# A change to a kernel

A Trainium2 kernel in raw Bass. Each change is traced through the code before it is run; then its result is given, and at the end why.

## The inputs

From the reference program:

~~~python
kernel_name = 'mk_adj_preln_d2_adj_r2_b6896c'
_drawn_inputs = setup_inputs
def setup_inputs(seed: int=0):
    np.random.seed(seed)
    _w = jnp.asarray
    def _rec_inputs():
        import jax
        import jax.numpy as jnp
        _gk = jax.random.key(seed)
        x = -0.000929 + 1 * jax.random.normal(jax.random.fold_in(_gk, 1), (4096, 128), jnp.float32)
        _a = jax.random.bernoulli(jax.random.fold_in(_gk, 2), 0.000976562, (4096, 4096))
        _af = _a.astype(jnp.float32)
        adj = _af
        return (x, adj)
    x, adj = _rec_inputs()
    def _L0_gnn_setup():
        import jax, jax.numpy as jnp
        import numpy as np
        N, IN_DIM, OUT_DIM, HEADS = (2048, 128, 128, 4)
        D_K = OUT_DIM // HEADS
        NEG_SLOPE = 0.2
        key = jax.random.key(seed)
        k1, k2, k3, k4, k5 = jax.random.split(key, 5)
        H = jax.random.normal(k1, (N, IN_DIM), dtype=jnp.float32)
        A = jax.random.randint(k2, (N, N), 0, 2).astype(jnp.float32)
        W = jax.random.normal(k3, (OUT_DIM, IN_DIM), dtype=jnp.float32) * (1.0 / np.sqrt(IN_DIM))
        a_l = jax.random.normal(k4, (HEADS, D_K), dtype=jnp.float32) * 0.1
        a_r = jax.random.normal(k5, (HEADS, D_K), dtype=jnp.float32) * 0.1
        return {'H': H, 'A': A, 'W': W, 'a_l': a_l, 'a_r': a_r}
    _L0_gnn_all = _L0_gnn_setup()
    _L0_gnn_in = {k: v for k, v in _L0_gnn_all.items() if k in ('W', 'a_l', 'a_r')}
    del _L0_gnn_all
    def _L1_gnn_setup():
        import jax, jax.numpy as jnp
        import numpy as np
        N, IN_FEAT, OUT_FEAT, H = (2048, 128, 128, 8)
        D = OUT_FEAT // H
        ADJ_DENSITY = 0.05
        key = jax.random.key(seed)
        kx, kw, kb, ka, kadj = jax.random.split(key, 5)
        x = jax.random.normal(kx, (N, IN_FEAT), dtype=jnp.float32)
        W = jax.random.normal(kw, (OUT_FEAT, IN_FEAT), dtype=jnp.float32) * (1.0 / np.sqrt(IN_FEAT))
        b = jax.random.normal(kb, (OUT_FEAT,), dtype=jnp.float32) * 0.01
        a = jax.random.normal(ka, (H, 2 * D), dtype=jnp.float32)
        adj_matrix = jax.random.bernoulli(kadj, ADJ_DENSITY, (N, N)).astype(jnp.float32)
        return {'x': x, 'W': W, 'b': b, 'a': a, 'adj_matrix': adj_matrix}
    _L1_gnn_all = _L1_gnn_setup()
    _L1_gnn_in = {k: v for k, v in _L1_gnn_all.items() if k in ('W', 'b', 'a')}
    del _L1_gnn_all
    return {'x': x, 'adj': adj, 'L0_gnn_W': _L0_gnn_in['W'], 'L0_gnn_a_l': _L0_gnn_in['a_l'], 'L0_gnn_a_r': _L0_gnn_in['a_r'], 'L1_gnn_W': _L1_gnn_in['W'], 'L1_gnn_b': _L1_gnn_in['b'], 'L1_gnn_a': _L1_gnn_in['a']}
def setup_inputs(seed=0):
    import zlib
    import numpy as np
    out = dict(_drawn_inputs(seed))
    spreads = {}
    factors = {'L0_gnn_a_l': 3.053, 'L1_gnn_b': 6.495}
    for name, (base, spread) in spreads.items():
        noise = np.random.default_rng([zlib.crc32(name.encode()), seed]).standard_normal(out[name].shape)
        drawn = base * np.exp(spread * noise) if base else spread * noise
        out[name] = jnp.asarray(drawn.astype(out[name].dtype))
    for name, factor in factors.items():
        out[name] = (out[name] * factor).astype(out[name].dtype)
    return out
~~~

## The kernel

This version passes the check below. Parts that the changes do not touch are left out, as marked.

~~~python
from contextlib import ExitStack
import concourse.bass as bass
from concourse import mybir
F32 = mybir.dt.float32
U32 = mybir.dt.uint32
I32 = mybir.dt.int32
BF16 = mybir.dt.bfloat16
ALU = mybir.AluOpType
ACT = mybir.ActivationFunctionType
AX_X = mybir.AxisListType.X
P = 128
N = 4096
D = 128
T = N // P
H0, H1 = 4, 8
D0, D1 = D // H0, D // H1
S0, S1 = D + 4 * H0, D + 4 * H1
SM = S1
SLOPE = 0.2
EPS = 1e-5
BIG = 1e30
# ... lines 22 to 27 stand in the diff
    m = Memory()
    def sb(name, shape, dt=F32):
        return ctx.enter_context(nc.sbuf_tensor(name, shape, dt))
    m.ident = sb("ident", [P, P])
    m.ones = sb("ones", [P, P])
    m.head0 = sb("head0", [P, H0])
    m.head1 = sb("head1", [P, H1])
    m.w_in = sb("w_in", [P, 2, D])
    m.a_in = sb("a_in", [P, 5])
    m.spread0 = sb("spread0", [P, 4 * H0])
    m.spread1 = sb("spread1", [P, 4 * H1])
    m.weights0 = sb("weights0", [P, S0])
    m.weights1 = sb("weights1", [P, S1])
    m.bias_row = sb("bias_row", [1, S1])
    m.eps = sb("eps", [P, 1])
    m.x_sb = sb("x_sb", [P, T, D])
    m.table = sb("table", [P, T, SM])
    m.stats = sb("stats", [P, T, 6])
    m.mean_var = sb("mean_var", [P, T, 2])
# ... lines 47 to 53 stand in the diff
        return ctx.enter_context(nc.semaphore(name))
    w_loaded, shapes, folded, on_pe, evacuated = (
        sem("w_loaded"), sem("shapes"), sem("folded"), sem("on_pe"), sem("evacuated"))
    with nc.Block() as block:
        @block.sync
        def _(sp):
            sp.dma_start(m.w_in[:, 0, :], W0[:, :]).then_inc(w_loaded, 16)
            sp.dma_start(m.w_in[:, 1, :], W1[:, :]).then_inc(w_loaded, 16)
            sp.dma_start(m.a_in[:, 0:1], ar.rearrange("h (d o) -> (h d) o", o=1)).then_inc(w_loaded, 16)
            sp.dma_start(m.a_in[:, 1:2], al.rearrange("h (d o) -> (h d) o", o=1)).then_inc(w_loaded, 16)
            sp.dma_start(m.a_in[:, 4:5], b1.rearrange("(d o) -> d o", o=1)).then_inc(w_loaded, 16)
            for half, col in ((1, 2), (0, 3)):
                for h in range(H1):
                    sp.dma_start(m.a_in[h * D1:(h + 1) * D1, col:col + 1],
                                 a1[h, half * D1:(half + 1) * D1].rearrange("(d o) -> d o", o=1)).then_inc(w_loaded, 16)
        @block.gpsimd
        def _(pool):
            pool.memset(m.ident[:, :], 0.0).then_inc(shapes, 1)
            pool.memset(m.ones[:, :], 1.0).then_inc(shapes, 1)
            pool.memset(m.head0[:, :], 1.0).then_inc(shapes, 1)
            pool.memset(m.head1[:, :], 1.0).then_inc(shapes, 1)
            pool.memset(m.eps[:, :], EPS).then_inc(shapes, 1)
            pool.wait_ge(shapes, 5)
            pool.affine_select(out=m.ident[:, :], in_=m.ident[:, :], compare_op=ALU.not_equal, fill=1.0,
                               base=0, pattern=[[-1, P]], channel_multiplier=1).then_inc(shapes, 1)
            for mask, heads, d in ((m.head0, H0, D0), (m.head1, H1, D1)):
                pool.affine_select(out=mask[:, :], in_=mask[:, :], compare_op=ALU.is_ge, fill=0.0,
                                   base=0, pattern=[[-d, heads]], channel_multiplier=1).then_inc(shapes, 1)
            pool.wait_ge(shapes, 8)
            for mask, heads, d in ((m.head0, H0, D0), (m.head1, H1, D1)):
                pool.affine_select(out=mask[:, :], in_=mask[:, :], compare_op=ALU.is_ge, fill=0.0,
                                   base=d - 1, pattern=[[d, heads]], channel_multiplier=-1).then_inc(shapes, 1)
        @block.vector
        def _(dve):
            dve.wait_ge(w_loaded, (5 + 2 * H1) * 16)
            dve.wait_ge(shapes, 10)
            for k in range(2):
                dve.tensor_scalar(m.spread0[:, 2 * k * H0:(2 * k + 1) * H0], m.head0[:, :], m.a_in[:, k:k + 1], None,
                                  ALU.mult).then_inc(folded, 1)
                dve.tensor_scalar(m.spread1[:, 2 * k * H1:(2 * k + 1) * H1], m.head1[:, :], m.a_in[:, 2 + k:3 + k],
                                  None, ALU.mult).then_inc(folded, 1)
            dve.wait_ge(folded, 4)
            for k in range(2):
                for sp_, h in ((m.spread0, H0), (m.spread1, H1)):
                    dve.tensor_scalar(sp_[:, (2 * k + 1) * h:(2 * k + 2) * h], sp_[:, 2 * k * h:(2 * k + 1) * h],
                                      SLOPE, None, ALU.mult).then_inc(folded, 1)
# ... lines 100 to 108 left out
        def _(pe):
            pe.wait_ge(w_loaded, (5 + 2 * H1) * 16)
            pe.wait_ge(shapes, 10)
            pe.transpose(m.psum[0][:, 0:D], m.w_in[:, 0, :], m.ident[:, :]).then_inc(on_pe, 1)
            pe.transpose(m.psum[1][:, 0:D], m.w_in[:, 1, :], m.ident[:, :]).then_inc(on_pe, 1)
            pe.wait_ge(folded, 8)
            pe.matmul(m.psum[2][:, 0:4 * H0], m.w_in[:, 0, :], m.spread0[:, :], start=True, stop=True).then_inc(on_pe, 1)
            pe.matmul(m.psum[3][:, 0:4 * H1], m.w_in[:, 1, :], m.spread1[:, :], start=True, stop=True).then_inc(on_pe, 1)
            pe.matmul(m.psum[4][0:1, 0:D], m.a_in[:, 4:5], m.ident[:, :], start=True, stop=True).then_inc(on_pe, 1)
            pe.matmul(m.psum[5][0:1, 0:4 * H1], m.a_in[:, 4:5], m.spread1[:, :], start=True, stop=True).then_inc(on_pe, 1)
def load_x(nc, ctx, m, x, tag):
    x_loaded = ctx.enter_context(nc.semaphore("x_loaded" + tag))
    with nc.Block() as block:
        @block.sync
        def _(sp):
            sp.dma_start(m.x_sb[:, :, :], x.rearrange("(t p) d -> p t d", p=P)).then_inc(x_loaded, 16)
            sp.wait_ge(x_loaded, 16)
def transform(nc, ctx, m, layer, tag):
    weights, cols = (m.weights0, S0) if layer == 0 else (m.weights1, S1)
    def sem(name):
        return ctx.enter_context(nc.semaphore(name + tag))
    stats_done, var_done, root_done, rstd_done, norm_done, turned, relu_done, product_done, stored = (
# ... lines 131 to 193 left out
def attend_any(nc, ctx, m, layer, adj, g, tag):
    heads, dh = (H0, D0) if layer == 0 else (H1, D1)
    def sem(name):
        return ctx.enter_context(nc.semaphore(name + tag))
    diag_done, spread_done, row_done, a_loaded, chain, shifted, exp_done, turned, turn_copied, summed, normed = (
        sem("diag_done"), sem("spread_done"), sem("row_done"), sem("a_loaded"), sem("chain"), sem("shifted"),
        sem("exp_done"), sem("turned"), sem("turn_copied"), sem("summed"), sem("normed"))
    STEPS = 7 if layer == 0 else 5
    with nc.Block() as block:
        @block.sync
        def _(sp):
            sp.dma_start(g.adj[:, :], adj[0:P, :]).then_inc(a_loaded, 16)
            with sp.Fori(1, heads * T) as k:
                sp.wait_ge(shifted, k)
                sp.dma_start(g.adj[:, :], adj[bass.ds((k % T) * P, P), :]).then_inc(a_loaded, 16)
# ... lines 209 to 220 left out
                    def step(ins):
                        ins.then_inc(chain, 1)
                        at[0] += 1
                        dve.wait_ge(chain, k * STEPS + at[0])
# ... lines 225 to 254 left out
        def _(act):
            with act.Fori(0, heads) as h:
                for c in range(NCH):
                    act.wait_ge(spread_done, h * NCH + c + 1)
                    act.activation(g.row[:, c * CHUNK:(c + 1) * CHUNK], m.psum[2][:, :], ACT.Copy).then_inc(row_done, 1)
                with act.Fori(0, T) as i:
                    k = h * T + i
                    act.wait_ge(shifted, k + 1)
                    act.activation(g.e[:, :], g.e[:, :], ACT.Exp, bias=g.top[:, 1:2],
                                   accum_out=g.top[:, 2:3]).then_inc(exp_done, 1)
        @block.tensor
        def _(pe):
            with pe.Fori(0, heads) as h:
                for c in range(NCH):
                    pe.wait_ge(diag_done, h * NCH + c + 1)
                    if c:
                        pe.wait_ge(row_done, h * NCH + c)
                    pe.matmul(m.psum[2][:, :], m.ones[:, :], g.diag[:, :, :], start=True, stop=True).then_inc(spread_done, 1)
                with pe.Fori(0, T) as i:
                    k = h * T + i
                    def turn(c):
                        if c >= 2:
                            pe.wait_ge(turn_copied, k * NCH + c - 1)
                        for b in range(BPC):
                            last = pe.transpose(m.psum[c % 2][:, b * P:(b + 1) * P],
                                                g.e[:, c * CHUNK + b * P:c * CHUNK + (b + 1) * P], m.ident[:, :])
                        last.then_inc(turned, 1)
                    pe.wait_ge(exp_done, k + 1)
                    turn(0)
                    for c in range(NCH):
                        if c + 1 < NCH:
                            turn(c + 1)
                        pe.wait_ge(turn_copied, k * NCH + c + 1)
                        for b in range(BPC):
                            blk = c * BPC + b
                            last = pe.matmul(m.psum[3][:, 0:dh], g.p_t[:, c % 2, b * P:(b + 1) * P],
                                             m.table[:, blk, bass.ds(h * dh, dh)], start=blk == 0, stop=blk == T - 1)
                        last.then_inc(summed, 1)
def finish_any(nc, ctx, m, layer, out, g, tag):
    def sem(name):
        return ctx.enter_context(nc.semaphore(name + tag))
    low, exp_done, high, added, written = sem("low"), sem("exp_done"), sem("high"), sem("added"), sem("written")
    flat = g.att[:, :, :].rearrange("p t d -> p (t d)")
    x_flat = m.x_sb[:, :, :].rearrange("p t d -> p (t d)")
    with nc.Block() as block:
        @block.vector
        def _(dve):
            if layer == 0:
                dve.tensor_scalar(g.e[:, :], flat, 0.0, None, ALU.min).then_inc(low, 1)
                dve.tensor_scalar(flat, flat, 0.0, -1.0, ALU.max, ALU.add).then_inc(high, 1)
                dve.wait_ge(high, 1)
                dve.wait_ge(exp_done, 1)
                dve.tensor_tensor(flat, flat, g.e[:, :], ALU.add).then_inc(high, 1)
                dve.wait_ge(high, 2)
            dve.tensor_tensor(x_flat, x_flat, flat, ALU.add).then_inc(added, 1)
        @block.scalar
        def _(act):
            if layer == 0:
                act.wait_ge(low, 1)
                act.activation(g.e[:, :], g.e[:, :], ACT.Exp).then_inc(exp_done, 1)
        @block.sync
        def _(sp):
            if layer == 1:
# ... lines 318 to 331 stand in the diff
    load_x(nc, ctx, m, x, "_any")
    for layer in range(2):
        transform(nc, ctx, m, layer, f"_nodes{layer}")
        attend_any(nc, ctx, m, layer, adj, g, f"_any{layer}")
        finish_any(nc, ctx, m, layer, out, g, f"_end{layer}")
def build(nc, x, adj, W0, al, ar, W1, b1, a1, out):
# ... lines 338 to 344 stand in the diff
    import numpy as _np
    import concourse.bacc as _bacc
    from concourse import mybir as _mybir
    from concourse.bass_utils import run_bass_kernel_spmd as _run
    nc = _bacc.Bacc("TRN2", target_bir_lowering=False, num_devices=1)
    arrays, args = {}, []
    for name in _INS:
        a = _np.ascontiguousarray(inputs[name])
        arrays[f"in_{name}_dram"] = a
        args.append(nc.dram_tensor(f"in_{name}_dram", a.shape, _mybir.dt.from_np(a.dtype), kind="ExternalInput").ap())
    for i, (shape, dtype) in enumerate(_OUTS):
        dt = _mybir.dt.from_np(_np.dtype(dtype))
        args.append(nc.dram_tensor(f"out_{i}_dram", shape, dt, kind="ExternalOutput").ap())
    build(nc, *args)
    r = _run(nc, [arrays], core_ids=[0])
    return r.results[0]["out_0_dram"]
~~~

## The check

Each version is built for the chip and then run in the instruction-level simulator with its race detector on. The run must end, and the outputs must be finite and agree with the reference within bounds. A version can fail by a data race, a semaphore race, a deadlock, NaN or inf, wrong values, a read of memory that it has not written, or a refusal by the build. The simulator fills memory that was never written with NaN and refuses most reads of bytes that still belong to an earlier tile.

## Change 1, to the kernel above

~~~diff
--- before.py
+++ after.py
@@ -22,6 +22,17 @@
 CHUNK = 512
 NCH = N // CHUNK
 BPC = CHUNK // P
+SEG = 1024
+NSEG = N // SEG
+FOUND = 8
+CAND = NSEG * FOUND
+K = 16
+EC = 5
+E = EC * P
+G0, G1 = D + 2 * H0, D + 2 * H1
+V0, V1 = D + H0, D + H1
+HIT = float(N)
+DEN_MAX = 1e30
 class Memory:
     pass
 def allocate(nc, ctx):
@@ -47,7 +58,8 @@
     m.rstd = sb("rstd", [P, T])
     m.normed = sb("normed", [P, 2, D])
     m.h_t = sb("h_t", [P, 2, P])
-    m.psum = [ctx.enter_context(nc.psum_tensor(f"bank{b}", [P, CHUNK], F32)) for b in range(8)]
+    m.psum_all = ctx.enter_context(nc.psum_tensor("psum_all", [P, 8 * CHUNK], F32))
+    m.psum = [m.psum_all[:, b * CHUNK:(b + 1) * CHUNK] for b in range(8)]
     return m
 def prepare(nc, ctx, m, W0, al, ar, W1, b1, a1):
     def sem(name):
@@ -318,14 +330,582 @@
                 sp.wait_ge(added, 1)
                 sp.dma_start(out.rearrange("(t p) d -> p t d", p=P), m.x_sb[:, :, :]).then_inc(written, 16)
                 sp.wait_ge(written, 16)
-def any_path(nc, ctx, m, x, adj, out):
+def allocate_sparse(nc, ctx):
+    f = Memory()
+    def sb(name, shape, dt=F32):
+        return ctx.enter_context(nc.sbuf_tensor(name, shape, dt))
+    f.adj = sb("adj_rows", [P, 3, N])
+    f.sign = sb("sign", [P, 2, N], BF16)
+    f.hit = sb("hit", [P, P], BF16)
+    f.ones_b = sb("ones_b", [64, P], BF16)
+    f.column = sb("column", [64, N], BF16)
+    f.before = sb("before", [P, P])
+    f.edge_no = sb("edge_no", [P, E])
+    f.my_edge = sb("my_edge", [P, EC, K])
+    f.slot_no = sb("slot_no", [P, K])
+    f.self_key = sb("self_key", [P, T])
+    f.ints = sb("ints", [P, E], I32)
+    f.sign_sum = sb("sign_sum", [P, T, 2])
+    f.cand = sb("cand", [P, 2, CAND])
+    f.last_found = sb("last_found", [P, T, NSEG])
+    f.rest = sb("rest", [P, CAND])
+    f.scrap = sb("scrap", [P, CAND])
+    f.scrap2 = sb("scrap2", [P, K])
+    f.degree = sb("degree", [P, T])
+    f.first = sb("first", [P, T])
+    f.end = sb("end", [P, T])
+    f.has_self = sb("has_self", [P, T])
+    f.rows = sb("rows", [P, 2 * K + 2 * H0])
+    f.row_scores = sb("row_scores", [P, T, 2 * H0])
+    f.self_sum = sb("self_sum", [P, T, 2 * H0])
+    f.ahead = sb("ahead", [P, 2, E])
+    f.member = sb("member", [P, 2, E])
+    f.member_t = sb("member_t", [P, 2, EC, P])
+    f.is_slot = sb("is_slot", [P, EC, K])
+    f.slot_val = sb("slot_val", [P, EC, K])
+    f.key = sb("key", [P, EC])
+    f.index = sb("index", [P, T, EC], U32)
+    f.edge_row = sb("edge_row", [P, 2, EC, 2 * H1])
+    f.gathered = sb("gathered", [P, 2, EC, G1])
+    f.pair = sb("pair", [P, EC, 2 * H1])
+    f.logit = sb("logit", [P, EC, H1])
+    f.value = sb("value", [P, 2, EC, V1])
+    f.sums = sb("sums", [P, T * V1])
+    f.den = sb("den", [P, T, H1])
+    f.total = sb("total", [P, D])
+    f.self_w = sb("self_w", [P, T])
+    f.full = sb("full", [P, 8])
+    f.full_sum = sb("full_sum", [P, 1])
+    f.flag = sb("flag", [1, 1], I32)
+    f.t0 = nc.dram_tensor("node_table0", (N, G0), F32).ap()
+    f.t1 = nc.dram_tensor("node_table1", (N, G1), F32).ap()
+    return f
+def one(i):
+    return bass.ds(i, 1)
+def sparse_constants(nc, ctx, m, f):
+    def sem(name):
+        return ctx.enter_context(nc.semaphore(name))
+    filled, copied = sem("filled"), sem("copied")
+    wide = f.adj[:, 0, :].bitcast(I32)
+    with nc.Block() as block:
+        @block.gpsimd
+        def _(pool):
+            pool.memset(f.hit[:, :], 0.0).then_inc(filled, 1)
+            pool.memset(f.ones_b[:, :], 1.0).then_inc(filled, 1)
+            pool.memset(f.before[:, :], 1.0).then_inc(filled, 1)
+            pool.iota(f.ints[:, :], [[1, E]], base=0, channel_multiplier=0).then_inc(filled, 1)
+            pool.iota(wide[0:1, :], [[64, N // 64], [0, 64]], base=0, channel_multiplier=0).then_inc(filled, 1)
+            pool.wait_ge(filled, 5)
+            pool.iota(wide[32:33, :], [[0, N // 64], [1, 64]], base=0, channel_multiplier=0).then_inc(filled, 1)
+            pool.wait_ge(filled, 6)
+            pool.iota(f.adj[:, 1, 0:EC * K].bitcast(I32), [[P, EC], [0, K]], base=0, channel_multiplier=1).then_inc(filled, 1)
+            pool.iota(f.adj[:, 2, 0:T].bitcast(I32), [[P, T]], base=N, channel_multiplier=1).then_inc(filled, 1)
+            pool.wait_ge(filled, 8)
+            pool.affine_select(out=f.hit[:, :], in_=f.hit[:, :], compare_op=ALU.not_equal, fill=HIT,
+                               base=0, pattern=[[-1, P]], channel_multiplier=1).then_inc(filled, 1)
+            pool.affine_select(out=f.before[:, :], in_=f.before[:, :], compare_op=ALU.is_gt, fill=0.0,
+                               base=0, pattern=[[1, P]], channel_multiplier=-1).then_inc(filled, 1)
+        @block.vector
+        def _(dve):
+            dve.memset(f.column[:, :], 0.0).then_inc(copied, 1)
+            dve.wait_ge(filled, 10)
+            dve.wait_ge(copied, 1)
+            dve.tensor_copy(f.column[0:1, :], wide[0:1, :]).then_inc(copied, 1)
+            dve.tensor_copy(f.column[32:33, :], wide[32:33, :]).then_inc(copied, 1)
+            dve.tensor_copy(f.edge_no[:, :], f.ints[:, :]).then_inc(copied, 1)
+            dve.tensor_copy(f.slot_no[:, :], f.ints[:, 0:K]).then_inc(copied, 1)
+            dve.tensor_copy(f.my_edge[:, :, :], f.adj[:, 1, 0:EC * K].bitcast(I32).rearrange("p (c k) -> p c k", c=EC)).then_inc(copied, 1)
+            dve.tensor_copy(f.self_key[:, :], f.adj[:, 2, 0:T].bitcast(I32)).then_inc(copied, 1)
+            dve.wait_ge(copied, 7)
+def publish(nc, ctx, m, f, layer):
+    def sem(name):
+        return ctx.enter_context(nc.semaphore(f"{name}_publish{layer}"))
+    sent, made, summed, folded = sem("sent"), sem("made"), sem("summed"), sem("folded")
+    dest, cols = (f.t0, G0) if layer == 0 else (f.t1, G1)
+    with nc.Block() as block:
+        @block.sync
+        def _(sp):
+            sp.dma_start(dest.rearrange("(t p) c -> p t c", p=P), m.table[:, :, 0:cols]).then_inc(sent, 16)
+            sp.wait_ge(sent, 16)
+        if layer == 0:
+            @block.vector
+            def _(dve):
+                dve.tensor_tensor(f.self_sum[:, :, :], m.table[:, :, D:D + 2 * H0], m.table[:, :, D + 2 * H0:S0],
+                                  ALU.add).then_inc(made, 1)
+                dve.wait_ge(made, 1)
+                dve.tensor_tensor(f.self_sum[:, :, 0:H0], f.self_sum[:, :, 0:H0], f.self_sum[:, :, H0:2 * H0],
+                                  ALU.max).then_inc(made, 1)
+                dve.wait_ge(made, 2)
+                for half in range(2):
+                    dve.tensor_tensor(f.row_scores[:, :, half * H0:(half + 1) * H0],
+                                      m.table[:, :, D + (2 + half) * H0:D + (3 + half) * H0],
+                                      f.self_sum[:, :, 0:H0], ALU.subtract).then_inc(made, 1)
+                dve.wait_ge(made, 4)
+        else:
+            @block.tensor
+            def _(pe):
+                for c in range(NCH):
+                    last = pe.matmul(m.psum[0][:, :], m.ones[:, :], m.table[:, c * BPC:(c + 1) * BPC, 0:D],
+                                     start=c == 0, stop=c == NCH - 1)
+                last.then_inc(summed, 1)
+            @block.vector
+            def _(dve):
+                dve.wait_ge(summed, 1)
+                dve.reduce_sum(f.total[:, :], m.psum[0][:, :].rearrange("p (b d) -> p d b", b=BPC), AX_X).then_inc(folded, 1)
+                dve.wait_ge(folded, 1)
+def find_and_attend0(nc, ctx, m, f, adj):
+    def sem(name):
+        return ctx.enter_context(nc.semaphore(name))
+    a_loaded = [sem("a_loaded0"), sem("a_loaded1")]
+    signed, keyed, searched = sem("signed"), sem("keyed"), sem("searched")
+    counted, ranked, placed, bounded, ahead_done = (
+        sem("counted"), sem("ranked"), sem("placed"), sem("bounded"), sem("ahead_done"))
+    member_done, spread, turned, member_t_done = sem("member_done"), sem("spread"), sem("turned_edges"), sem("member_t_done")
+    picking, indexed, row_copied = sem("picking"), sem("indexed"), sem("row_copied")
+    gathered = [sem("gathered0"), sem("gathered1")]
+    paired, logits_done, weighed, valued, summed, stored = (
+        sem("paired"), sem("logits_done"), sem("weighed"), sem("valued"), sem("summed"), sem("sums_stored"))
+    kept = sem("kept")
+    key_bank = [m.psum_all[:, 0:SEG], m.psum_all[:, SEG:2 * SEG]]
+    place_ps = m.psum[4][:, 0:1]
+    spread_ps = m.psum[5][:, 0:EC * 40].rearrange("p (c k) -> p c k", c=EC)
+    turn_ps, turn_last_ps = m.psum[6], m.psum[4][:, P:2 * P]
+    sum_ps = m.psum[7][:, 0:V0]
+    W = 2 * K + 2 * H0
+    ACC = EC * 16
+    def steps(engine, step):
+        for i in range(4):
+            step(i, i % 2, i // 2, i < T, i >= 1, i >= 3)
+        with engine.Fori(2, T // 2 - 1) as j:
+            for u in range(2):
+                step(2 * j + u, u, j, True, True, True)
+        for i in range(T - 2, T + 3):
+            step(i, i % 2, i // 2, i < T, i - 1 < T, True)
+    def past(i, n):
+        return not isinstance(i, int) or i >= n
+    with nc.Block() as block:
+        @block.sync
+        def _(sp):
+            def load(i, u):
+                sp.dma_start(f.adj[:, u, :], adj[bass.ds(i * P, P), :]).then_inc(a_loaded[u], 16)
+            load(0, 0)
+            load(1, 1)
+            with sp.Fori(1, T // 2) as j:
+                for u in range(2):
+                    sp.wait_ge(signed, 2 * (2 * j + u - 1))
+                    load(2 * j + u, u)
+        @block.scalar
+        def _(act):
+            def sign(i, u, j, half):
+                if half == 0:
+                    act.wait_ge(a_loaded[u], 16 * j + 16)
+                    if past(i, 2):
+                        act.wait_ge(keyed, NSEG * (i - 1))
+                cols = slice(half * N // 2, (half + 1) * N // 2)
+                act.activation(f.sign[:, u, cols], f.adj[:, u, cols], ACT.Sign,
+                               accum_out=f.sign_sum[:, one(i), half:half + 1]).then_inc(signed, 1)
+            def step(i, u, j, search, pack, attend):
+                more = not isinstance(i, int) or i + 1 < T
+                v = 1 - u
+                if attend:
+                    act.wait_ge(logits_done, i - 2)
+                    if past(i, 5):
+                        act.wait_ge(summed, i - 4)
+                    act.activation(f.value[:, v, :, D:V0], f.logit[:, :, 0:H0], ACT.Exp).then_inc(weighed, 1)
+                if more:
+                    sign(i + 1, v, j + u, 0)
+                if pack:
+                    act.wait_ge(bounded, 2 * i)
+                    if past(i, 3):
+                        act.wait_ge(member_done, i - 2)
+                    act.activation(f.ahead[:, v, :], f.edge_no[:, :], ACT.Relu, scale=-1.0,
+                                   bias=f.first[:, one(i - 1)]).then_inc(ahead_done, 1)
+                if more:
+                    sign(i + 1, v, j + u, 1)
+                if attend:
+                    act.wait_ge(summed, i - 2)
+                    act.activation(f.sums[:, bass.ds((i - 3) * V0, V0)], sum_ps, ACT.Copy).then_inc(stored, 1)
+                if pack:
+                    act.wait_ge(turned, i)
+                    if past(i, 3):
+                        act.wait_ge(summed, i - 2)
+                    act.activation(f.member_t[:, v, 0:4, :], turn_ps, ACT.Copy).then_inc(member_t_done, 1)
+                    act.activation(f.member_t[:, v, 4, :], turn_last_ps, ACT.Copy).then_inc(member_t_done, 1)
+            sign(0, 0, 0, 0)
+            sign(0, 0, 0, 1)
+            steps(act, step)
+        @block.tensor
+        def _(pe):
+            def keys(i, u, seg):
+                pe.wait_ge(signed, 2 * i + 1 + seg // 2)
+                if past(i, 1) or seg >= 2:
+                    pe.wait_ge(searched, NSEG * i + seg - 1)
+                for b in range(2):
+                    cols = slice(seg * SEG + b * CHUNK, seg * SEG + (b + 1) * CHUNK)
+                    out_ps = key_bank[seg % 2][:, b * CHUNK:(b + 1) * CHUNK]
+                    pe.matmul(out_ps, f.hit[:, :], f.sign[:, u, cols], start=True, stop=False)
+                    last = pe.matmul(out_ps, f.ones_b[:, :], f.column[:, cols], start=False, stop=True)
+                last.then_inc(keyed, 1)
+            def step(i, u, j, search, pack, attend):
+                v = 1 - u
+                if search:
+                    keys(i, u, 0)
+                    keys(i, u, 1)
+                if pack:
+                    pe.wait_ge(counted, i)
+                    if past(i, 2):
+                        pe.wait_ge(bounded, 2 * (i - 1))
+                        pe.wait_ge(member_t_done, 2 * (i - 1))
+                    pe.matmul(place_ps, f.before[:, :], f.degree[:, one(i - 1)], start=True, stop=True).then_inc(placed, 1)
+                if search:
+                    keys(i, u, 2)
+                    keys(i, u, 3)
+                if attend:
+                    pe.wait_ge(valued, i - 2)
+                    pe.wait_ge(weighed, i - 2)
+                    pe.wait_ge(member_t_done, 2 * (i - 2))
+                    if past(i, 4):
+                        pe.wait_ge(stored, i - 3)
+                    for c in range(EC):
+                        last = pe.matmul(sum_ps, f.member_t[:, v, c, :], f.value[:, v, c, 0:V0],
+                                         start=c == 0, stop=c == EC - 1)
+                    last.then_inc(summed, 1)
+                if pack:
+                    pe.wait_ge(member_done, i)
+                    pe.wait_ge(ranked, 6 * i)
+                    if past(i, 2):
+                        pe.wait_ge(row_copied, i - 1)
+                        pe.wait_ge(member_t_done, 2 * (i - 1))
+                    for c in range(EC):
+                        last = pe.matmul(spread_ps[:, c, :], f.member[:, v, c * P:(c + 1) * P], f.rows[:, :],
+                                         start=True, stop=True)
+                    last.then_inc(spread, 1)
+                    for c in range(EC):
+                        to = turn_ps[:, c * P:(c + 1) * P] if c < 4 else turn_last_ps
+                        last = pe.transpose(to, f.member[:, v, c * P:(c + 1) * P], m.ident[:, :])
+                    last.then_inc(turned, 1)
+            steps(pe, step)
+        @block.vector
+        def _(dve):
+            idle = dve.alloc_register("idle")
+            dve.reg_mov(idle, 0)
+            def wait_apart(semaphore, value):
+                dve.wait_ge(semaphore, value)
+                if not isinstance(value, int):
+                    dve.reg_add(idle, idle, 1)
+            def search(i, u, seg):
+                if past(i, 2) and seg == 0:
+                    wait_apart(kept, i - 1)
+                wait_apart(keyed, NSEG * i + seg + 1)
+                dve.max(f.cand[:, u, seg * FOUND:(seg + 1) * FOUND], key_bank[seg % 2]).then_inc(searched, 1)
+            def rank(i, u):
+                dve.wait_ge(searched, NSEG * (i + 1))
+                row = f.cand[:, u, :]
+                if past(i, 1):
+                    dve.wait_ge(spread, i)
+                    dve.wait_ge(counted, i)
+                dve.tensor_scalar(f.scrap[:, :], row, HIT, 0.0, ALU.is_ge, ALU.add,
+                                  accum_out=f.degree[:, one(i)]).then_inc(counted, 1)
+                dve.tensor_copy(f.last_found[:, one(i), :], row.rearrange("p (s k) -> p s k", k=FOUND)[:, :, FOUND - 1]
+                                ).then_inc(kept, 1)
+                dve.max(f.rows[:, 0:FOUND], row).then_inc(ranked, 1)
+                wait_apart(ranked, 6 * i + 1)
+                dve.match_replace(f.rest[:, :], f.rows[:, 0:FOUND], row, 0.0).then_inc(ranked, 1)
+                wait_apart(ranked, 6 * i + 2)
+                dve.max(f.rows[:, FOUND:K], f.rest[:, :]).then_inc(ranked, 1)
+                dve.tensor_copy(f.rows[:, 2 * K:W], f.row_scores[:, one(i), :]).then_inc(ranked, 1)
+                dve.wait_ge(ranked, 6 * i + 4)
+                dve.tensor_scalar(f.scrap2[:, :], f.rows[:, 0:K], f.self_key[:, one(i)], 0.0, ALU.is_equal, ALU.add,
+                                  accum_out=f.has_self[:, one(i)]).then_inc(ranked, 1)
+            def step(i, u, j, do_search, pack, attend):
+                v = 1 - u
+                if attend:
+                    dve.wait_ge(gathered[v], ACC * (j + u - 1))
+                    dve.wait_ge(row_copied, i - 2)
+                    if past(i, 4):
+                        dve.wait_ge(weighed, i - 3)
+                        dve.wait_ge(logits_done, i - 3)
+                    dve.tensor_tensor(f.pair[:, :, 0:2 * H0], f.gathered[:, v, :, D:G0], f.edge_row[:, v, :, 0:2 * H0],
+                                      ALU.add).then_inc(paired, 1)
+                    dve.wait_ge(paired, i - 2)
+                    dve.tensor_tensor(f.logit[:, :, 0:H0], f.pair[:, :, 0:H0], f.pair[:, :, H0:2 * H0],
+                                      ALU.max).then_inc(logits_done, 1)
+                if do_search:
+                    search(i, u, 0)
+                if pack:
+                    dve.wait_ge(placed, i)
+                    dve.wait_ge(counted, i)
+                    dve.tensor_copy(f.first[:, one(i - 1)], place_ps).then_inc(bounded, 1)
+                    dve.tensor_tensor(f.end[:, one(i - 1)], place_ps, f.degree[:, one(i - 1)], ALU.add).then_inc(bounded, 1)
+                    dve.wait_ge(bounded, 2 * i)
+                    dve.tensor_scalar(f.rows[:, K:2 * K], f.slot_no[:, :], f.first[:, one(i - 1)], None,
+                                      ALU.add).then_inc(ranked, 1)
+                if do_search:
+                    search(i, u, 1)
+                if attend:
+                    dve.wait_ge(weighed, i - 2)
+                    if past(i, 5):
+                        dve.wait_ge(summed, i - 4)
+                    dve.tensor_tensor(
+                        f.value[:, v, :, 0:D].rearrange("p c (h d) -> p c h d", h=H0),
+                        f.gathered[:, v, :, 0:D].rearrange("p c (h d) -> p c h d", h=H0),
+                        f.value[:, v, :, D:V0][:, :, :, None].to_broadcast([P, EC, H0, D0]),
+                        ALU.mult).then_inc(valued, 1)
+                if pack:
+                    dve.wait_ge(ahead_done, i)
+                    if past(i, 3):
+                        dve.wait_ge(turned, i - 2)
+                    dve.scalar_tensor_tensor(out=f.member[:, v, :], in0=f.edge_no[:, :], scalar=f.end[:, one(i - 1)],
+                                             in1=f.ahead[:, v, :], op0=ALU.is_lt, op1=ALU.is_gt).then_inc(member_done, 1)
+                if do_search:
+                    search(i, u, 2)
+                    search(i, u, 3)
+                if pack:
+                    dve.wait_ge(spread, i)
+                    if past(i, 2):
+                        dve.wait_ge(indexed, i - 1)
+                    dve.tensor_tensor(f.is_slot[:, :, :], f.my_edge[:, :, :], spread_ps[:, :, K:2 * K],
+                                      ALU.is_equal).then_inc(picking, 1)
+                    dve.wait_ge(picking, 3 * (i - 1) + 1)
+                    dve.tensor_tensor(f.slot_val[:, :, :], f.is_slot[:, :, :], spread_ps[:, :, 0:K],
+                                      ALU.mult).then_inc(picking, 1)
+                    dve.wait_ge(picking, 3 * (i - 1) + 2)
+                    dve.reduce_sum(f.key[:, :], f.slot_val[:, :, :], AX_X).then_inc(picking, 1)
+                    dve.wait_ge(picking, 3 * (i - 1) + 3)
+                    dve.tensor_scalar(f.index[:, one(i - 1), :], f.key[:, :], -HIT, 0.0, ALU.add, ALU.max).then_inc(indexed, 1)
+                    dve.tensor_copy(f.edge_row[:, v, :, 0:2 * H0], spread_ps[:, :, 2 * K:W]).then_inc(row_copied, 1)
+                if do_search:
+                    rank(i, u)
+            steps(dve, step)
+        @block.gpsimd
+        def _(pool):
+            def gather(t, v):
+                pool.wait_ge(indexed, t + 1)
+                if past(t, 2):
+                    pool.wait_ge(valued, t - 1)
+                for c in range(EC):
+                    pool.indirect_dma_start(out=f.gathered[:, v, c, 0:G0], out_offset=None, in_=f.t0[:, :],
+                                            in_offset=bass.IndirectOffsetOnAxis(ap=f.index[:, t, c:c + 1], axis=0)
+                                            ).then_inc(gathered[v], 16)
+            for t in range(T):
+                gather(t, t % 2)
+def finish0(nc, ctx, m, f):
+    def sem(name):
+        return ctx.enter_context(nc.semaphore(name))
+    chain, low, exp_done = sem("finish0_chain"), sem("finish0_low"), sem("finish0_exp")
+    sums = f.sums[:, 0:T * V0].rearrange("p (t v) -> p t v", t=T)
+    part = f.adj[:, 0, :].rearrange("p (t d) -> p t d", t=T)
+    neg = f.adj[:, 1, :].rearrange("p (t d) -> p t d", t=T)
+    with nc.Block() as block:
+        @block.vector
+        def _(dve):
+            at = [0]
+            def link(ins):
+                at[0] += 1
+                ins.then_inc(chain, 1)
+                dve.wait_ge(chain, at[0])
+            link(dve.tensor_scalar(f.self_w[:, :], f.has_self[:, :], -1.0, 1.0, ALU.mult, ALU.add))
+            link(dve.tensor_tensor(part, m.table[:, :, 0:D], f.self_w[:, :, None].to_broadcast([P, T, D]), ALU.mult))
+            link(dve.tensor_tensor(part, part, sums[:, :, 0:D], ALU.add))
+            link(dve.tensor_tensor(f.den[:, :, 0:H0], sums[:, :, D:V0], f.self_w[:, :, None].to_broadcast([P, T, H0]), ALU.add))
+            link(dve.tensor_scalar(f.sums[:, 0:T * H0].rearrange("p (t h) -> p t h", t=T), f.den[:, :, 0:H0], DEN_MAX, 0.0,
+                                   ALU.is_le, ALU.add, accum_out=f.full[:, 0:1]))
+            link(dve.reciprocal(f.den[:, :, 0:H0], f.den[:, :, 0:H0]))
+            for h in range(H0):
+                dve.tensor_tensor(part[:, :, h * D0:(h + 1) * D0], part[:, :, h * D0:(h + 1) * D0],
+                                  f.den[:, :, h:h + 1].to_broadcast([P, T, D0]), ALU.mult).then_inc(chain, 1)
+            at[0] += H0
+            dve.wait_ge(chain, at[0])
+            dve.tensor_scalar(neg, part, 0.0, None, ALU.min).then_inc(low, 1)
+            link(dve.tensor_scalar(part, part, 0.0, -1.0, ALU.max, ALU.add))
+            link(dve.tensor_tensor(m.x_sb[:, :, :], m.x_sb[:, :, :], part, ALU.add))
+            dve.wait_ge(exp_done, 1)
+            link(dve.tensor_tensor(m.x_sb[:, :, :], m.x_sb[:, :, :], neg, ALU.add))
+        @block.scalar
+        def _(act):
+            act.wait_ge(low, 1)
+            act.activation(neg, neg, ACT.Exp).then_inc(exp_done, 1)
+def attend1(nc, ctx, m, f):
+    def sem(name):
+        return ctx.enter_context(nc.semaphore(name + "_l1"))
+    ahead_done, member_done, spread, turned, member_t_done, row_copied = (
+        sem("ahead_done"), sem("member_done"), sem("spread"), sem("turned"), sem("member_t_done"), sem("row_copied"))
+    gathered = [sem("gathered0"), sem("gathered1")]
+    paired, logits_done, weighed, less_one, valued, summed, stored = (
+        sem("paired"), sem("logits_done"), sem("weighed"), sem("less_one"), sem("valued"), sem("summed"), sem("stored"))
+    spread_ps = m.psum[5][:, 0:EC * 2 * H1].rearrange("p (c k) -> p c k", c=EC)
+    turn_ps, turn_last_ps = m.psum[6], m.psum[4][:, P:2 * P]
+    sum_ps = m.psum[7][:, 0:V1]
+    ACC = EC * 16
+    def steps(engine, step):
+        for i in range(4):
+            step(i, i % 2, i // 2, True, i >= 1)
+        with engine.Fori(2, T // 2) as j:
+            for u in range(2):
+                step(2 * j + u, u, j, True, True)
+        step(T, 0, T // 2, False, True)
+    def past(i, n):
+        return not isinstance(i, int) or i >= n
+    with nc.Block() as block:
+        @block.scalar
+        def _(act):
+            def step(i, u, j, pack, attend):
+                v = 1 - u
+                if pack:
+                    if past(i, 2):
+                        act.wait_ge(member_done, i - 1)
+                    act.activation(f.ahead[:, u, :], f.edge_no[:, :], ACT.Relu, scale=-1.0,
+                                   bias=f.first[:, one(i)]).then_inc(ahead_done, 1)
+                    act.wait_ge(turned, i + 1)
+                    if past(i, 2):
+                        act.wait_ge(summed, i - 1)
+                    act.activation(f.member_t[:, u, 0:4, :], turn_ps, ACT.Copy).then_inc(member_t_done, 1)
+                    act.activation(f.member_t[:, u, 4, :], turn_last_ps, ACT.Copy).then_inc(member_t_done, 1)
+                if attend:
+                    act.wait_ge(logits_done, i)
+                    if past(i, 2):
+                        act.wait_ge(less_one, i - 1)
+                    act.activation(f.pair[:, :, 0:H1], f.logit[:, :, :], ACT.Exp).then_inc(weighed, 1)
+                    act.wait_ge(summed, i)
+                    act.activation(f.sums[:, bass.ds((i - 1) * V1, V1)], sum_ps, ACT.Copy).then_inc(stored, 1)
+            steps(act, step)
+        @block.tensor
+        def _(pe):
+            def step(i, u, j, pack, attend):
+                v = 1 - u
+                if pack:
+                    pe.wait_ge(member_done, i + 1)
+                    if past(i, 1):
+                        pe.wait_ge(row_copied, i)
+                        pe.wait_ge(member_t_done, 2 * i)
+                    for c in range(EC):
+                        last = pe.matmul(spread_ps[:, c, :], f.member[:, u, c * P:(c + 1) * P],
+                                         m.table[:, one(i), D + 2 * H1:S1], start=True, stop=True)
+                    last.then_inc(spread, 1)
+                    for c in range(EC):
+                        to = turn_ps[:, c * P:(c + 1) * P] if c < 4 else turn_last_ps
+                        last = pe.transpose(to, f.member[:, u, c * P:(c + 1) * P], m.ident[:, :])
+                    last.then_inc(turned, 1)
+                if attend:
+                    pe.wait_ge(valued, i)
+                    pe.wait_ge(member_t_done, 2 * i)
+                    if past(i, 2):
+                        pe.wait_ge(stored, i - 1)
+                    for c in range(EC):
+                        last = pe.matmul(sum_ps, f.member_t[:, v, c, :], f.value[:, v, c, :], start=c == 0, stop=c == EC - 1)
+                    last.then_inc(summed, 1)
+            steps(pe, step)
+        @block.vector
+        def _(dve):
+            def step(i, u, j, pack, attend):
+                v = 1 - u
+                if pack:
+                    dve.wait_ge(ahead_done, i + 1)
+                    if past(i, 2):
+                        dve.wait_ge(turned, i - 1)
+                    dve.scalar_tensor_tensor(out=f.member[:, u, :], in0=f.edge_no[:, :], scalar=f.end[:, one(i)],
+                                             in1=f.ahead[:, u, :], op0=ALU.is_lt, op1=ALU.is_gt).then_inc(member_done, 1)
+                if attend:
+                    dve.wait_ge(gathered[v], ACC * (j + u))
+                    dve.wait_ge(row_copied, i)
+                    if past(i, 2):
+                        dve.wait_ge(less_one, i - 1)
+                    dve.tensor_tensor(f.value[:, v, :, 0:2 * H1], f.gathered[:, v, :, D:G1], f.edge_row[:, v, :, :],
+                                      ALU.add).then_inc(paired, 1)
+                    dve.wait_ge(paired, i)
+                    dve.tensor_tensor(f.logit[:, :, :], f.value[:, v, :, 0:H1], f.value[:, v, :, H1:2 * H1],
+                                      ALU.max).then_inc(logits_done, 1)
+                if pack:
+                    dve.wait_ge(spread, i + 1)
+                    dve.tensor_copy(f.edge_row[:, u, :, :], spread_ps).then_inc(row_copied, 1)
+                if attend:
+                    dve.wait_ge(weighed, i)
+                    dve.wait_ge(logits_done, i)
+                    if past(i, 3):
+                        dve.wait_ge(summed, i - 2)
+                    dve.tensor_scalar(f.value[:, v, :, D:V1], f.pair[:, :, 0:H1], 1.0, None, ALU.subtract).then_inc(less_one, 1)
+                    dve.wait_ge(less_one, i)
+                    dve.tensor_tensor(
+                        f.value[:, v, :, 0:D].rearrange("p c (h d) -> p c h d", h=H1),
+                        f.gathered[:, v, :, 0:D].rearrange("p c (h d) -> p c h d", h=H1),
+                        f.value[:, v, :, D:V1][:, :, :, None].to_broadcast([P, EC, H1, D1]),
+                        ALU.mult).then_inc(valued, 1)
+            steps(dve, step)
+        @block.gpsimd
+        def _(pool):
+            for t in range(T):
+                if t >= 2:
+                    pool.wait_ge(valued, t - 1)
+                for c in range(EC):
+                    pool.indirect_dma_start(out=f.gathered[:, t % 2, c, 0:G1], out_offset=None, in_=f.t1[:, :],
+                                            in_offset=bass.IndirectOffsetOnAxis(ap=f.index[:, t, c:c + 1], axis=0)
+                                            ).then_inc(gathered[t % 2], 16)
+def finish1(nc, ctx, m, f, out):
+    def sem(name):
+        return ctx.enter_context(nc.semaphore(name))
+    chain, added, written, tallied, flagged = (
+        sem("finish1_chain"), sem("finish1_added"), sem("written"), sem("tallied"), sem("flagged"))
+    sums = f.sums[:, 0:T * V1].rearrange("p (t v) -> p t v", t=T)
+    part = f.adj[:, 0, :].rearrange("p (t d) -> p t d", t=T)
+    scrap = f.adj[:, 1, :]
+    with nc.Block() as block:
+        @block.vector
+        def _(dve):
+            at = [0]
+            def link(ins):
+                at[0] += 1
+                ins.then_inc(chain, 1)
+                dve.wait_ge(chain, at[0])
+            link(dve.tensor_scalar(f.den[:, :, :], sums[:, :, D:V1], float(N), None, ALU.add))
+            link(dve.tensor_scalar(scrap[:, 0:T * H1].rearrange("p (t h) -> p t h", t=T), f.den[:, :, :], DEN_MAX, 0.0,
+                                   ALU.is_le, ALU.add, accum_out=f.full[:, 1:2]))
+            link(dve.reciprocal(f.den[:, :, :], f.den[:, :, :]))
+            link(dve.tensor_tensor(part, sums[:, :, 0:D], f.total[:, None, :].to_broadcast([P, T, D]), ALU.add))
+            for h in range(H1):
+                dve.tensor_tensor(part[:, :, h * D1:(h + 1) * D1], part[:, :, h * D1:(h + 1) * D1],
+                                  f.den[:, :, h:h + 1].to_broadcast([P, T, D1]), ALU.mult).then_inc(chain, 1)
+            at[0] += H1
+            dve.wait_ge(chain, at[0])
+            dve.tensor_tensor(m.x_sb[:, :, :], m.x_sb[:, :, :], part, ALU.add).then_inc(added, 1)
+            link(dve.tensor_scalar(scrap[:, 0:T * NSEG], f.last_found[:, :, :].rearrange("p t s -> p (t s)"), HIT, 0.0, ALU.is_lt, ALU.add, accum_out=f.full[:, 2:3]))
+            link(dve.tensor_scalar(scrap[:, 0:T], f.degree[:, :], float(K), 0.0, ALU.is_le, ALU.add, accum_out=f.full[:, 3:4]))
+            link(dve.tensor_scalar(scrap[:, 0:T], f.end[:, :], float(E), 0.0, ALU.is_le, ALU.add, accum_out=f.full[:, 4:5]))
+            link(dve.tensor_tensor(scrap[:, 0:T], f.sign_sum[:, :, 0], f.sign_sum[:, :, 1], ALU.add))
+            link(dve.tensor_tensor(scrap[:, 0:T], scrap[:, 0:T], f.degree[:, :], ALU.is_equal))
+            link(dve.reduce_sum(f.full[:, 5:6], scrap[:, 0:T], AX_X))
+            link(dve.reduce_sum(f.full_sum[:, :], f.full[:, 0:6], AX_X))
+            dve.wait_ge(tallied, 1)
+            every = float(P * T * (H0 + H1 + NSEG + 3))
+            dve.tensor_scalar(f.flag[0:1, 0:1], m.psum[0][0:1, 0:1], every, None, ALU.not_equal).then_inc(flagged, 1)
+            dve.wait_ge(flagged, 1)
+        @block.tensor
+        def _(pe):
+            pe.wait_ge(chain, 4 + H1 + 7)
+            pe.matmul(m.psum[0][0:1, 0:1], f.full_sum[:, :], m.ones[:, 0:1], start=True, stop=True).then_inc(tallied, 1)
+        @block.sync
+        def _(sp):
+            sp.wait_ge(added, 1)
+            sp.dma_start(out.rearrange("(t p) d -> p t d", p=P), m.x_sb[:, :, :]).then_inc(written, 16)
+            sp.wait_ge(written, 16)
+def sparse_path(nc, ctx, m, f, x, adj, out):
+    load_x(nc, ctx, m, x, "")
+    sparse_constants(nc, ctx, m, f)
+    transform(nc, ctx, m, 0, "_0")
+    publish(nc, ctx, m, f, 0)
+    find_and_attend0(nc, ctx, m, f, adj)
+    finish0(nc, ctx, m, f)
+    transform(nc, ctx, m, 1, "_1")
+    publish(nc, ctx, m, f, 1)
+    attend1(nc, ctx, m, f)
+    finish1(nc, ctx, m, f, out)
+def any_path(nc, ctx, m, f, x, adj, out):
     def sb(name, shape, dt=F32):
         return ctx.enter_context(nc.sbuf_tensor(name, shape, dt))
     g = Memory()
-    g.adj = sb("any_adj", [P, N])
-    g.e = sb("any_e", [P, N])
-    g.row = sb("any_row", [P, N])
-    g.att = sb("any_att", [P, T, D])
+    g.adj = f.adj[:, 0, :]
+    g.e = f.adj[:, 1, :]
+    g.row = f.adj[:, 2, :]
+    g.att = f.sums[:, 0:T * D].rearrange("p (t d) -> p t d", t=T)
     g.diag = sb("any_diag", [P, BPC, P])
     g.p_t = sb("any_p_t", [P, 2, CHUNK])
     g.top = sb("any_top", [P, 4])
@@ -338,7 +918,12 @@
     with ExitStack() as ctx:
         m = allocate(nc, ctx)
         prepare(nc, ctx, m, W0, al, ar, W1, b1, a1)
-        any_path(nc, ctx, m, x, adj, out)
+        f = allocate_sparse(nc, ctx)
+        sparse_path(nc, ctx, m, f, x, adj, out)
+        failed = nc.values_load(f.flag[0:1, 0:1], min_val=0, max_val=1, skip_runtime_bounds_check_because="0 or 1")
+        with nc.If(failed > 0):
+            nc.all_engine_barrier()
+            any_path(nc, ctx, m, f, x, adj, out)
 _INS = ['x', 'adj', 'L0_gnn_W', 'L0_gnn_a_l', 'L0_gnn_a_r', 'L1_gnn_W', 'L1_gnn_b', 'L1_gnn_a']
 _OUTS = [((4096, 128), 'float32')]
 def kernel(**inputs):
~~~

### Trace

1. Hunks in order.
   - Constants: `SEG=1024`, `NSEG=4`, `CAND=32`, `K=16`, `EC=5`, `E=640`, `G0=136`, `G1=144`, `V0=132`, `V1=136`.
   - `m.psum` becomes eight 512-column slices of one 4096-column `psum_all`.
   - New: buffers `f.*`, DRAM `node_table0/1`, and blocks `sparse_constants`, `publish`, `find_and_attend0`, `finish0`, `attend1`, `finish1`.
   - `any_path` reuses `f.adj` and `f.sums`. `build` runs it under `nc.If(failed > 0)`.

2. Space. The printed `m` buffers come to about 44 KB per partition. `f` is about 132.5 KB (adj 49152, sign 16384, sums 17408, column 8192, gathered 5760, value 5440, three of 5120, the rest small). `any_*` adds some 6 KB. That is near 183 KB against about 208 KiB usable. PSUM is 4096 × 4 B = 16 KiB, and each slice starts on a bank boundary.

3. Constants block. `filled` reaches 5, 6 and 8 before the dependent `affine_select`s, and 10 before the copies. Row 0 of `column` is 64·(c//64) ≤ 4032 and row 32 is c%64, both exact in bf16. `hit` is 4096 on the diagonal, so the key is 4096·sign + c: a non-hit is at most 4095 and a hit at least 4096. `column`'s memset is waited on (`copied, 1`) before its rows are overwritten.

4. Key banks. Segments 0 and 2 use banks 0–1, segments 1 and 3 banks 2–3. `pe.wait_ge(searched, NSEG * i + seg - 1)`: at i=0, seg 2 the value is 1 (seg 0 searched); at i=5, seg 0 it is 19, tile 4's seg 2; at i=31, seg 3 it is 126, tile 31's seg 1. `signed` 2i+1 and 2i+2 match the two halves. ACT's overwrite of `f.sign[u]` waits for `keyed` 4(i−1), all keys of tile i−2.

5. Loads. `signed` 2(2j+u−1) means both halves of tile 2j+u−2 are done. ACT waits 16j+16 on a semaphore per buffer, and `sign(i + 1, v, j + u, ..)` maps u=1 to tile 2j+2, slot 0, count j+1. The DMA page of the Trainium skill warns against two in-flight DMAs sharing one semaphore; here the next load in a slot follows the consumed one.

6. Do place and the last transpose collide in bank 4? `place_ps` waits for `bounded` 2(i−1) and `member_t_done` 2(i−1), so older DVE and ACT reads are finished. The transpose waits for `member_done` i, which DVE issues after `dve.wait_ge(bounded, 2 * i)`. So both readers are clear of the bank before PE writes it.

7. Spread, bank 5: five single-matmul groups in disjoint 40-column strips, so nothing later accumulates on cleared bits. PE waits for `row_copied` i−1. The earlier `spread_ps` readers of that tile were closed by the `picking` waits.

8. `f.rows` is overwritten in `rank(i)`: does PE still read it? `dve.wait_ge(spread, i)` covers tile i−1. Each tile gives six `ranked` increments: max, replace, max, scores, self, then the slot numbers one step later. PE's `ranked, 6 * i` therefore needs all six of tile i−1, and all 40 columns are written first. `cand[u]` reuse is covered by `kept` and by the earlier `ranked` and `counted` waits.

9. Edge selection. `ahead = relu(first - e)` and `(e < end) > ahead` select first ≤ e < end. `before` is strictly k<m, giving the prefix sum. The slot match gives one key per edge; an empty edge gives 0 − 4096 clipped to 0, a legal row. Its `member_t` row is zero and its value finite.

10. Attend at step i handles tile i−3, in slot v.
   - `gathered[v]` count j+u−1: i=3 gives 1; i=10 (j=5) gives 4, for tile 7; i=34 (j=17) gives 16, for tile 31.
   - `value[v]` writers wait for `summed` i−4, which is tile i−5. `logit` waits for `weighed` i−3. PE waits for `stored` i−3.
   - A gather of tile t waits for `valued` t−1, so slot and semaphore are free.

11. Deadlock in a middle step? DVE search 0 needs keys 0, which needs only earlier work. `place` follows keys 1 and `rank(i-1)`. Keys 3 needs search 1. DVE gives `valued` and `member_done` before search 2, and PE uses them after keys 3. ACT's `ahead` needs only `bounded`, and PE's spread does not need ACT's later copies. The order has no cycle. The epilogue 30..34 packs through tile 31 and attends 27..31.

12. `publish` waits for the table store before any gather. `self_sum` and `row_scores` are chained by `made`. `finish0`'s `f.sums` scratch write follows the waited reads, and `neg` passes to ACT through `low` and back through `exp_done`. The later overwrite of `part` follows its reader on the same queue, with no wait between them. `finish_any` runs that form too.

13. `attend1`: DVE writes `f.value[:, v, :, 0:2 * H1]` with no `summed` wait before it; can PE still read tile i−3 there? In a pack step DVE has first waited for `ahead_done` i+1. ACT issues that only after its previous step's `act.wait_ge(summed, i)`, that is `summed` i−1. At i=10 `summed` ≥ 9 and tile 7 needs 8. At i=32, without pack, step 31 had required `ahead_done` 32, hence `summed` 30, and tile 29 needs 30. The ordering goes through ACT and holds.

14. Rest of `attend1`: `pair` waits for `less_one` i−1, `turn_ps` for `member_t_done` 2i, bank 5 for `row_copied` i, bank 7 for `stored` i−1. `gathered[v]` count j+u: i=1 gives 1, i=32 gives 16.

15. `finish1`: 4 + 8 + 7 chain increments equal PE's wait. Columns 0..5 of `full` are all written, and `every` = 4096·19 = 77824 is exact. One 1024-column segment holds about one hit, so eight or more over 16384 segments has a chance near one in six. That only sets the flag, and `any_path` then reloads x and recomputes under distinct semaphore names.

16. Operand rules: Pool touches no PSUM; each DVE instruction has at most one PSUM tensor input; the key matmuls pair bf16 with bf16. The printed semaphores total under the 256 on the core, of which some are reserved. Part of `transform` and `attend_any` is left out and is not judged.

17. No fault found. The riskiest access is `attend1`'s early scratch write into `f.value`, closed by DVE's `ahead_done` wait behind ACT's `summed` wait. Residual doubt lies in builder handling of register offsets and the conditional. The forecast is a pass.

Verdict before the run: it passes the check (chance of passing: 79 in 100).

### Result

The version passed the check.

## Why change 1 passed

A near version failed with a data race:

~~~text
PsumBankConflict: PSUM bank conflict (core 0): DVE READ(psum_all) and the earlier PE WRITE(psum_all) both use PSUM bank 5, partitions 0-31, and nothing orders them: the earlier instruction is PE instruction #113 and engine DVE is only synchronized with PE instructions through #108.
Prior Instruction I-729 :  PE Matmult out=[dt.float32@psum_all_set+2816:[[4096, 128], [1, 128]]] in=[dt.float32@ident_set:[[128, 128], [1, 128]], dt.float32@member_set+512:[[1280, 128], [1, 128]]] start_tensor_calc=True stop_tensor_calc=True is_transpose=True tile_size=(128, 128) tile_position=(0, 0)  update:S[turned_edges]++1
[cut]
~~~

From that version to this one:

~~~diff
--- before.py
+++ after.py
@@ -470,5 +470,5 @@
     place_ps = m.psum[4][:, 0:1]
     spread_ps = m.psum[5][:, 0:EC * 40].rearrange("p (c k) -> p c k", c=EC)
-    turn_ps, turn_last_ps = m.psum[6], m.psum[5][:, 256:256 + P]
+    turn_ps, turn_last_ps = m.psum[6], m.psum[4][:, P:2 * P]
     sum_ps = m.psum[7][:, 0:V0]
     W = 2 * K + 2 * H0
@@ -556,4 +556,5 @@
                     if past(i, 2):
                         pe.wait_ge(bounded, 2 * (i - 1))
+                        pe.wait_ge(member_t_done, 2 * (i - 1))
                     pe.matmul(place_ps, f.before[:, :], f.degree[:, one(i - 1)], start=True, stop=True).then_inc(placed, 1)
                 if search:
@@ -734,5 +735,5 @@
         sem("paired"), sem("logits_done"), sem("weighed"), sem("less_one"), sem("valued"), sem("summed"), sem("stored"))
     spread_ps = m.psum[5][:, 0:EC * 2 * H1].rearrange("p (c k) -> p c k", c=EC)
-    turn_ps, turn_last_ps = m.psum[6], m.psum[5][:, 256:256 + P]
+    turn_ps, turn_last_ps = m.psum[6], m.psum[4][:, P:2 * P]
     sum_ps = m.psum[7][:, 0:V1]
     ACC = EC * 16
@@ -922,4 +923,5 @@
         failed = nc.values_load(f.flag[0:1, 0:1], min_val=0, max_val=1, skip_runtime_bounds_check_because="0 or 1")
         with nc.If(failed > 0):
+            nc.all_engine_barrier()
             any_path(nc, ctx, m, f, x, adj, out)
 _INS = ['x', 'adj', 'L0_gnn_W', 'L0_gnn_a_l', 'L0_gnn_a_r', 'L1_gnn_W', 'L1_gnn_b', 'L1_gnn_a']
~~~

Bank 5 was the weak place. DVE starts reading `spread_ps` after `dve.wait_ge(spread, i)`, but PE counts `spread` on the last of the five spread matmuls and goes straight on to five transposes counted on `turned`, which DVE has not waited for. In this version those go to `turn_ps, turn_last_ps = m.psum[6], m.psum[4][:, P:2 * P]`, so bank 5 has no PE write in flight.

In the near version the fifth went to `m.psum[5][:, 256:256 + P]`. Its output offset 2816 is 5 × 512 + 256, and its update is `turned_edges`. DVE was synchronised through PE #108; the named write is #113, five later, so #108 is likely the last spread matmul. The message and the Trainium skill's PSUM page agree on the rule: disjoint columns still conflict in one bank and quadrant.

Bank 4 then needs both directions. `pe.wait_ge(member_t_done, 2 * (i - 1))` holds the next `place_ps` matmul until ACT has read the last transpose. PE's `member_done` wait, behind DVE's `bounded, 2 * i`, holds the transposes until `place_ps` has been read. `attend1` had the same layout and gets the same move; its conflict was not run.

On a chip. No chip run of this version is shown, and a pass in the simulator leaves that open.

The trace in hindsight. The forecast was right. Step 6 decided it by closing bank 4 both ways; step 7 cleared bank 5 without saying that DVE reads it while the transposes run, the point the near run shows. Step 11 is false in "ACT's `ahead` needs only `bounded`": from i=3 it also has `act.wait_ge(member_done, i - 2)`, which DVE gives in step i−2, two steps before, so no cycle follows. Step 17's doubt about register offsets and the conditional is settled for the build and the simulator only.

To carry over. When a PSUM tile is placed in another's bank, check every engine that reads the neighbour against PE work issued after the increment it waits for, and add the reverse wait before PE next writes that bank.
